# A change to a kernel

A Trainium2 kernel in raw Bass. Each change is traced through the code before it is run; then its result is given, and at the end why.

## The inputs

From the reference program:

~~~python
kernel_name = 'mk_rec_standalone_d1_rec_r8_f2e3e9'
_drawn_inputs = setup_inputs
def setup_inputs(seed: int=0):
    np.random.seed(seed)
    _w = jnp.asarray
    def _rec_inputs():
        import jax
        import jax.numpy as jnp
        _rk = jax.random.key(seed)
        r_sequence_ids = jax.random.randint(jax.random.fold_in(_rk, 1), (512, 200), 35, 109962, jnp.int32)
        return r_sequence_ids
    r_sequence_ids = _rec_inputs()
    def _L0_rec_setup():
        import jax, jax.numpy as jnp
        import numpy as np
        N_ITEMS = 12500
        HIDDEN = 512
        BATCH = 64
        SEQ = 200
        key = jax.random.key(seed)
        k1, k2, k3 = jax.random.split(key, 3)
        sequence_ids = jax.random.randint(k1, (BATCH, SEQ), 0, 13750, dtype=jnp.int64 if jax.config.jax_enable_x64 else jnp.int32)
        emb_table = jax.random.normal(k2, (N_ITEMS, HIDDEN), dtype=jnp.float32) * 0.02
        proj_w = jax.random.normal(k3, (HIDDEN, N_ITEMS), dtype=jnp.float32) * 0.02
        proj_b = jnp.zeros((N_ITEMS,), dtype=jnp.float32)
        return {'sequence_ids': sequence_ids, 'emb_table': emb_table, 'proj_w': proj_w, 'proj_b': proj_b}
    _L0_rec_all = _L0_rec_setup()
    _L0_rec_in = {k: v for k, v in _L0_rec_all.items() if k in ('emb_table', 'proj_w', 'proj_b')}
    del _L0_rec_all
    return {'r_sequence_ids': r_sequence_ids, 'L0_rec_emb_table': _L0_rec_in['emb_table'], 'L0_rec_proj_w': _L0_rec_in['proj_w'], 'L0_rec_proj_b': _L0_rec_in['proj_b']}
def setup_inputs(seed=0):
    import zlib
    import numpy as np
    out = dict(_drawn_inputs(seed))
    spreads = {'L0_rec_proj_b': (0.0, 0.1)}
    factors = {'L0_rec_emb_table': 2.919, 'L0_rec_proj_w': 2.915}
    for name, (base, spread) in spreads.items():
        noise = np.random.default_rng([zlib.crc32(name.encode()), seed]).standard_normal(out[name].shape)
        drawn = base * np.exp(spread * noise) if base else spread * noise
        out[name] = jnp.asarray(drawn.astype(out[name].dtype))
    for name, factor in factors.items():
        out[name] = (out[name] * factor).astype(out[name].dtype)
    return out
~~~

## The kernel

This version passes the check below. Parts that the changes do not touch are left out, as marked.

~~~python
from contextlib import ExitStack
import concourse.bass as bass
from concourse import mybir
ALU = mybir.AluOpType
ACT = mybir.ActivationFunctionType
AX = mybir.AxisListType
F32 = mybir.dt.float32
F32R = mybir.dt.float32r
I32 = mybir.dt.int32
U32 = mybir.dt.uint32
P = 128
PAIR = 2
SLOTS = 8
HALF = SLOTS // 2
LEFT, RIGHT, ALL = range(HALF), range(HALF, SLOTS), range(SLOTS)
RING = 5
LOW = 32
def build_program(nc, ids_dram, table_dram, weight_dram, bias_dram, out_dram):
    users, seq = ids_dram.shape
    items, hidden = table_dram.shape
    tiles = users // P
# ... lines 22 to 33 stand in the diff
        def ps(name, shape):
            return ctx.enter_context(nc.psum_tensor(name, shape, F32))
        def sem(name):
            return ctx.enter_context(nc.semaphore(name))
        ids = sb("ids", [P, tiles, seq], I32)
        keys = sb("keys", [P, tiles, seq], F32)
        top = sb("top", [P, tiles, SLOTS], F32)
        pick = sb("pick", [P, tiles, 2, SLOTS], I32)
        keep = sb("keep", [P, tiles, 2, SLOTS], F32)
        first = sb("first", [P, 2, SLOTS], F32)
        count = sb("count", [P, tiles], F32)
        denom = sb("denom", [P, tiles], F32)
        share = sb("share", [P, tiles], F32)
        most = sb("most", [1, tiles], F32)
        within = sb("within", [1, tiles], F32)
        most_up = sb("most_up", [1, tiles], I32)
# ... lines 50 to 59 stand in the diff
        w_hi = sb("w_hi", [P, RING, depth, chunk], F32R)
        w_lo = sb("w_lo", [P, RING, depth, chunk], F32R)
        out_sb = sb("out_sb", [P, RING, chunk], F32)
        bias_parts = sb("bias_parts", [P, steps, chunk], F32R)
        bias_flat = bias_parts[:, :, :].rearrange("p i n -> p (i n)")
# ... lines 65 to 73 stand in the diff
        out_ps = [ps(f"out_ps{b}", [P, chunk]) for b in range(RING)]
        user_ps = [ps(f"user_ps{t}", [P, depth, P]) for t in range(PAIR)]
        count_ps = ps("count_ps", [P, tiles * P])
        ids_landed = sem("ids_landed")
        bias_landed = sem("bias_landed")
        ramps_made = sem("ramps_made")
        keys_made = sem("keys_made")
        counted = sem("counted")
        count_steps = sem("count_steps")
        bias_cleared = sem("bias_cleared")
        pick_row_steps = sem("pick_row_steps")
        ident_made = sem("ident_made")
        bias_rounded = sem("bias_rounded")
        counts_turned = sem("counts_turned")
        rounds_ready = sem("rounds_ready")
        sorted_steps = [sem(f"sorted_steps{q}") for q in range(tiles)]
# ... lines 90 to 95 stand in the diff
        mean_turned = [sem(f"mean_turned{q}") for q in range(tiles)]
        user_hi_ready = [sem(f"user_hi_ready{q}") for q in range(tiles)]
        user_lo_ready = [sem(f"user_lo_ready{q}") for q in range(tiles)]
        w_landed = [sem(f"w_landed{j}") for j in range(RING)]
        w_hi_ready = [sem(f"w_hi_ready{j}") for j in range(RING)]
        w_lo_ready = [sem(f"w_lo_ready{j}") for j in range(RING)]
        out_summed = [sem(f"out_summed{b}") for b in range(RING)]
        out_copied = [sem(f"out_copied{b}") for b in range(RING)]
        out_stored = [sem(f"out_stored{b}") for b in range(RING)]
        bias_row_landed = sem("bias_row_landed")
        spreads_started = sem("spreads_started")
        bias_wide_ready = [sem(f"bias_wide_ready{j}") for j in range(RING)]
        w_view = weight_dram.rearrange("(k p) n -> p k n", p=P)
# ... lines 109 to 118 stand in the diff
            n = len(leg[0]) * j + t
            return n % RING, n // RING
        def place_first(leg, j, t):
            return j, t
        def uses(leg, i, before):
            return i * len(leg[0]) + (leg[1] + before)
        def columns(leg, i, j):
# ... lines 126 to 137 stand in the diff
        def _(sp):
# ... lines 139 to 149 stand in the diff
                sp.wait_ge(w_lo_ready[j], n)
                sp.dma_start(w_raw[:, j], w_view[:, :, columns(leg, i, j)]).then_inc(w_landed[j], 16)
            def load_bias(leg, i, m):
                if not (isinstance(m, int) and m == 0):
# ... lines 154 to 160 stand in the diff
            sp.wait_ge(mean_steps[tiles - 1], 1)
# ... lines 162 to 177 stand in the diff
                        rows[:, h, k, :], None, table_dram,
                        bass.IndirectOffsetOnAxis(pick[:, q, h, k:k + 1].bitcast(U32), 0),
                        bounds_check=items - 1, oob_is_err=False).then_inc(row_landed[q][h][k], 16)
# ... lines 181 to 211 stand in the diff
                pool.wait_ge(bias_row_landed, m * 16 + 16)
                for j in range(RING):
                    if last_leg is None:
                        pool.wait_ge(mean_steps[tiles - 1], 1)
                    else:
                        width = len(last_leg[0])
                        b, before = place(last_leg, j, width - 1)
                        pool.wait_ge(out_copied[b], uses(last_leg, last, before + 2 - width))
                    pool.sem_inc(spreads_started, 1)
                    pool.partition_broadcast(bias_wide[:, j, :], bias_row[:, j * chunk:(j + 1) * chunk]
                                             ).then_inc(bias_wide_ready[j], 1)
            def rest(q):
# ... lines 224 to 228 left out
                with pool.If(n_doubles[q] > 0):
# ... lines 230 to 233 left out
                    pool.wait_ge(rows_added[q], n_doubles[q] * (2 * SLOTS) + late_rounds * SLOTS)
                    pool.sem_inc(gathers_started, 1)
# ... lines 236 to 240 left out
            pool.wait_ge(rows_added[2], (late_rounds - 1) * SLOTS)
            start_round(3, half(3, 0), 0)
            gather(3, half(3, 0), ALL)
            pool.wait_ge(rows_added[2], n_halves[2] * HALF)
            pool.sem_inc(gathers_started, 1)
            start_round(3, half(3, 1), 0)
            gather(3, half(3, 1), ALL)
            for r in range(2, late_rounds - 1):
                start_round(3, half(3, r), r // 2)
                gather(3, half(3, r), ALL)
            rest(3)
# ... lines 252 to 260 stand in the diff
            pe.wait_ge(ident_made, 1)
            for q in range(tiles):
# ... lines 263 to 268 stand in the diff
                    mm = pe.transpose(user_ps[q % PAIR][:, k, :], acc[:, q % PAIR, 0, k * P:(k + 1) * P], ident[:, :])
                mm.then_inc(mean_turned[q], 1)
            def user_parts_ready(q):
                pe.wait_ge(user_hi_ready[q], 1)
                pe.wait_ge(user_lo_ready[q], 1)
            def project(leg, i, j, t, b, before):
# ... lines 275 to 277 left out
                pe.wait_ge(out_copied[b], uses(leg, i, before) + 1)
# ... lines 279 to 281 left out
                for k in range(depth):
                    hi, lo = user_hi[:, q, k, :], user_lo[:, q, k, :]
                    pe.matmul(out_ps[b][:, :], hi, w_hi[:, j, k, :], start=(not forth and k == 0), stop=False)
                    pe.matmul(out_ps[b][:, :], hi, w_lo[:, j, k, :], start=False, stop=False)
                    mm = pe.matmul(out_ps[b][:, :], lo, w_hi[:, j, k, :], start=False, stop=(k == depth - 1))
                mm.then_inc(out_summed[b], 1)
            def project_step(leg, i, turn=None):
                for j in range(RING):
                    if turn is not None and j == RING - 1:
# ... lines 291 to 317 stand in the diff
                act.sem_inc(out_copied[b], 1)
                act.sem_inc(out_stored[b], 16)
            def take_high(leg, i, j, where=place):
                if leg is None:
                    act.wait_ge(w_landed[j], 16)
                else:
                    act.wait_ge(w_landed[j], (i + (leg[2] + 1)) * 16 + 16)
                    b, before = where(leg, j, len(leg[0]) - 1)
                    act.wait_ge(out_summed[b], uses(leg, i, before) + 1)
                act.activation(w_hi[:, j], w_raw[:, j], ACT.Copy).then_inc(w_hi_ready[j], 1)
            def user_high(q):
                act.wait_ge(mean_turned[q], 1)
                act.activation(user_hi[:, q], user_ps[q % PAIR][:, :, :], ACT.Copy).then_inc(user_hi_ready[q], 1)
            def copy_out(leg, i, b, before):
                act.wait_ge(out_summed[b], uses(leg, i, before) + 1)
                act.wait_ge(out_stored[b], uses(leg, i, before) * 16 + 16)
                act.activation(out_sb[:, b, :], out_ps[b][:, :], ACT.Copy).then_inc(out_copied[b], 1)
            def store(leg, i, j, t, b, before):
                act.wait_ge(out_copied[b], uses(leg, i, before) + 2)
                q = leg[0][t]
                act.dma_start(out_dram[q * P:(q + 1) * P, columns(leg, i, j)], out_sb[:, b, :]
                              ).then_inc(out_stored[b], 16)
            def forth_step(leg, i, turned=None):
                width = len(leg[0])
                for j in range(RING):
# ... lines 343 to 349 stand in the diff
                        store(leg, i, j, t, *place(leg, j, t))
            def back_step(leg, i, more=True):
                for j in range(RING):
                    if more:
                        take_high(leg, i, j)
                    for t in range(len(leg[0])):
                        store(leg, i, j, t, *place(leg, j, t))
            act.wait_ge(bias_cleared, 1)
            act.wait_ge(bias_landed, 32)
            for lo in (0, LOW):
                act.activation(bias_parts[lo:lo + RING], bias_raw[lo:lo + RING], ACT.Copy).then_inc(bias_rounded, 1)
            for j in range(RING):
# ... lines 362 to 388 stand in the diff
        def _(dve):
            taken = [[0] for _ in range(tiles)]
            ROUND_STEPS = 3
            def step(q, ins):
                taken[q][0] += 1
                ins.then_inc(sorted_steps[q], 1)
            def settled(q, base=0):
                dve.wait_ge(sorted_steps[q], base + taken[q][0])
            def refill(q, h, base=0):
                dve.tensor_scalar(pick[:, q, h, :], top[:, q, :], -1.0, float(items), ALU.mult, ALU.add
                                  ).then_inc(picks_ready[q][h], 1)
                step(q, dve.match_replace(keys[:, q, :], top[:, q, :], keys[:, q, :], 0.0))
                settled(q, base)
                step(q, dve.tensor_scalar(keep[:, q, h, :], pick[:, q, h, :], float(items), None, ALU.is_lt))
                step(q, dve.max(top[:, q, :], keys[:, q, :]))
            def first_refill(q, h):
# ... lines 405 to 412 left out
                step(q, dve.max(top[:, q, :], keys[:, q, :]))
            def add_rows(q, h, used, r, slots, between={}):
                for k in slots:
                    row, weight, total = rows[:, h, k, :], keep[:, q, h, k:k + 1], acc[:, q % PAIR, k % 2, :]
                    dve.wait_ge(row_landed[q][h][k], 16 * used + 16)
                    if isinstance(r, int) and r == 0 and k < 2:
                        dve.tensor_scalar(total, row, weight, None, ALU.mult).then_inc(rows_added[q], 1)
                    else:
# ... lines 421 to 430 stand in the diff
            def add_round(q, h, used, r, between={}):
                if isinstance(r, int) and r == 0:
                    settled(q)
                add_rows(q, h, used, r, ALL, between)
                end_round(q, h, r)
            def take_low(n, j):
# ... lines 437 to 442 stand in the diff
                dve.wait_ge(mean_steps[q], 1)
                dve.tensor_scalar(total, total, share[:, q:q + 1], None, ALU.mult).then_inc(mean_steps[q], 1)
            def user_low(q):
                dve.wait_ge(user_hi_ready[q], 1)
                dve.tensor_tensor(user_lo[:, q], user_ps[q % PAIR][:, :, :], user_hi[:, q].bitcast(F32), ALU.subtract
# ... lines 448 to 453 left out
            step(0, dve.max(top[:, 0, :], keys[:, 0, :]))
            dve.wait_ge(keys_made, 2)
            dve.tensor_scalar(valid, keys[:, :, :], 0.0, None, ALU.is_gt).then_inc(counted, 1)
            first_refill(0, 0)
            first_refill(0, 1)
# ... lines 459 to 531 stand in the diff
            def half_round(q, r, part):
                add_rows(q, half(q, r), r // 2, r, (LEFT, RIGHT)[part])
                if part == 1:
                    end_round(q, half(q, r), r)
            def rest(q):
                last = late_rounds - 1
                add_rows(q, half(q, last), last // 2, last, LEFT)
                with dve.If(n_halves[q] > 2 * last + 1):
                    add_rows(q, half(q, last), last // 2, last, RIGHT)
                    end_round(q, half(q, last), last)
                with dve.If(n_doubles[q] > 0):
                    with dve.Fori(0, n_doubles[q]) as d:
                        for r in (late_rounds, late_rounds + 1):
                            add_round(q, half(q, r), d + r // 2, d * 2 + r)
                dve.wait_ge(rows_added[q], last * SLOTS + HALF)
# ... lines 547 to 553 stand in the diff
                refill(3, half(3, r))
# ... lines 555 to 575 stand in the diff
            mean(3)
            user_low(3)
            def add_bias(leg, i, m, j, b, before):
                dve.wait_ge(bias_wide_ready[j], m + 1)
                dve.wait_ge(out_stored[b], uses(leg, i, before) * 16 + 16)
                dve.wait_ge(out_summed[b], uses(leg, i, before) + 1)
                dve.tensor_tensor(out_sb[:, b, :], out_ps[b][:, :], bias_wide[:, j, :], ALU.add
                                  ).then_inc(out_copied[b], 1)
            def back_step(leg, i, m, more=True):
                for j in range(RING):
                    for t in range(len(leg[0])):
                        add_bias(leg, i, m, j, *place(leg, j, t))
                    if more:
# ... lines 589 to 597 stand in the diff
    from concourse.bass_utils import run_bass_kernel_spmd
    given = {"ids": r_sequence_ids, "table": L0_rec_emb_table, "weight": L0_rec_proj_w, "bias": L0_rec_proj_b}
    arrays = {f"{name}_dram": np.ascontiguousarray(a) for name, a in given.items()}
    nc = bacc.Bacc("TRN2", target_bir_lowering=False, num_devices=1)
    args = [nc.dram_tensor(name, a.shape, mybir.dt.from_np(a.dtype), kind="ExternalInput").ap()
            for name, a in arrays.items()]
# ... lines 604 to 608 left out
~~~

## The check

Each version is built for the chip and then run in the instruction-level simulator with its race detector on. The run must end, and the outputs must be finite and agree with the reference within bounds. A version can fail by a data race, a semaphore race, a deadlock, NaN or inf, wrong values, a read of memory that it has not written, or a refusal by the build. The simulator fills memory that was never written with NaN and refuses most reads of bytes that still belong to an earlier tile. The race detector takes semaphore waits and drains, with what follows from them, as order. Queue order serves between TensorE's matmuls and transposes, except in the row-tile case below; on another engine it does not order a compute instruction's write after an earlier compute instruction's read, whatever the distance. It also counts as data races, when nothing orders them, two engines on one PSUM bank and 32-partition quadrant, reads included; two matmuls from different row tiles of one tiling mode into one bank and quadrant; and two Pool instructions in which different Q7 cores both read or both write the same 16 partitions, the cores being counted from each operand's start partition. A wait on an engine's compute instruction covers its earlier compute instructions. Most reads of SBUF or PSUM bytes last written under another tensor's name are refused, padding included.

## Change 1, to the kernel above

~~~diff
--- before.py
+++ after.py
@@ -22,12 +22,12 @@
     depth = hidden // P
     chunk = items // (RING * RING)
     steps = items // (chunk * RING)
-    early = 3
-    late = steps - early
-    assert chunk * RING * steps == items and chunk <= 512 and chunk % 2 == 0 and tiles == 4 and steps == 5
-    first_rounds = 2
+    late = 2
+    middle = steps - 2 - late
+    assert chunk * RING * steps == items and chunk <= 512 and chunk % 2 == 0 and tiles == 4 and middle == 1
+    first_rounds = (3, 2)
     late_rounds = 5
-    assert max(first_rounds + 1, late_rounds) * SLOTS <= seq
+    assert max(first_rounds[0] + 1, late_rounds) * SLOTS <= seq
     with ExitStack() as ctx:
         def sb(name, shape, dt):
             return ctx.enter_context(nc.sbuf_tensor(name, shape, dt))
@@ -50,10 +50,10 @@
         halves = sb("halves", [1, tiles], I32)
         loops_up = sb("loops_up", [1, tiles], I32)
         loops = sb("loops", [1, tiles], I32)
-        left_added = sb("left_added", [1, 1], I32)
         valid = ids[:, :, :].bitcast(F32)
         rows = sb("rows", [P, 2, SLOTS, hidden], F32)
         acc = sb("acc", [P, PAIR, 2, hidden], F32)
+        diagonals = acc[:, 1, :, :].rearrange("p a n -> p (a n)").rearrange("p (k m) -> p k m", m=P)
         user_hi = sb("user_hi", [P, tiles, depth, P], F32R)
         user_lo = sb("user_lo", [P, tiles, depth, P], F32R)
         w_raw = sb("w_raw", [P, RING, depth, chunk], F32)
@@ -65,9 +65,11 @@
         bias_raw = out_sb[:, :, :]
         pick_row = sb("pick_row", [P, RING, P], F32R)
         ident = sb("ident", [P, P], F32)
-        ramp = acc[:, 0, :, :].rearrange("p a n -> p (a n)")[:, 0:RING * P].bitcast(I32)
-        pick_low = acc[:, 1, :, :].rearrange("p a n -> p (a n)")[:, 0:RING * P]
-        ramp_sq = acc[:, 1, :, :].rearrange("p a n -> p (a n)")[:, RING * P:RING * P + P].bitcast(I32)
+        share_diagonal = sb("share_diagonal", [P, P], F32)
+        room = w_raw[:, RING - 1, :, :].rearrange("p k n -> p (k n)")
+        ramp = room[:, 0:RING * P].bitcast(I32)
+        pick_low = room[:, RING * P:2 * RING * P]
+        ramp_sq = room[:, 2 * RING * P:(2 * RING + 1) * P].bitcast(I32)
         bias_wide = rows[:, 0, :, :].rearrange("p k n -> p (k n)")[:, 0:RING * chunk].rearrange(
             "p (j n) -> p j n", n=chunk)
         bias_row = rows[0:1, 1, :, :].rearrange("p k n -> p (k n)")[:, 0:RING * chunk]
@@ -90,6 +92,10 @@
         picks_ready = [[sem(f"picks_ready{q}_{h}") for h in range(2)] for q in range(tiles)]
         row_landed = [[[sem(f"row_landed{q}_{h}_{k}") for k in range(SLOTS)] for h in range(2)]
                       for q in range(tiles)]
+        acc_cleared = sem("acc_cleared")
+        diagonals_ready = sem("diagonals_ready")
+        share_diagonal_ready = sem("share_diagonal_ready")
+        rows_summed = sem("rows_summed")
         gathers_started = sem("gathers_started")
         rows_added = [sem(f"rows_added{q}") for q in range(tiles)]
         mean_steps = [sem(f"mean_steps{q}") for q in range(tiles)]
@@ -109,10 +115,13 @@
         bias_view = bias_dram.rearrange("(i j n) -> j i n", j=RING, n=chunk)
         bias_line = bias_dram.rearrange("(o n) -> o n", o=1)
         block = ctx.enter_context(nc.Block())
-        FORTH_EARLY = ((0, 1), 0, 0, 0, 1)
-        FORTH_LATE = ((0, 1, 2), 2 * early, early, early, 1)
-        BACK_LATE = ((3,), 2 * early + 3 * late, steps - 1, steps - 1, -1)
-        BACK_EARLY = ((2, 3), 2 * early + 4 * late, steps - 1 + late, early - 1, -1)
+        FIRST = ((0,), 0, 0, 0, 1)
+        SECOND = ((0, 1), 1, 1, 1, 1)
+        MIDDLE = ((0, 1), 3, 2, 2, 1)
+        LATE = ((0, 1, 2), 3 + 2 * middle, 2 + middle, 2 + middle, 1)
+        BACK_LATE = ((3,), 3 + 2 * middle + 3 * late, steps - 1, steps - 1, -1)
+        BACK_MIDDLE = ((2, 3), 3 + 2 * middle + 4 * late, steps - 1 + late, steps - 1 - late, -1)
+        BACK_FIRST = ((1, 2, 3), 5 + 4 * middle + 4 * late, 2 * steps - 2, 0, -1)
         all_uses = 4 * steps
         loads = steps - 1 + steps
         def place(leg, j, t):
@@ -126,12 +135,12 @@
             return bass.ds(i * (leg[4] * RING * chunk) + (leg[3] * RING + j) * chunk, chunk)
         def half(q, r):
             return (r + (q == 3)) % 2
-        least_halves = (2 * first_rounds + 1,) * PAIR + (2 * late_rounds - 1,) * (tiles - PAIR)
+        least_halves = tuple(2 * n + 1 for n in first_rounds) + (2 * late_rounds - 1,) * (tiles - PAIR)
         def load_counts(engine):
             n_halves = [engine.value_load(halves[0:1, q:q + 1], min_val=least_halves[q],
                                           max_val=seq // HALF if q < PAIR else 2 * late_rounds)
                         for q in range(tiles)]
-            n_doubles = [engine.value_load(loops[0:1, q:q + 1], min_val=2 if q < PAIR else 0,
+            n_doubles = [engine.value_load(loops[0:1, q:q + 1], min_val=(1, 2, 0, 0)[q],
                                            max_val=(seq // SLOTS + 1) // 2) for q in range(tiles)]
             return n_halves, n_doubles
         @block.sync
@@ -139,11 +148,14 @@
             sp.dma_start(ids[:, :, :], ids_dram.rearrange("(t p) s -> p t s", p=P)).then_inc(ids_landed, 16)
             sp.dma_start(bias_raw[0:RING], bias_view).then_inc(bias_landed, 16)
             sp.dma_start(bias_raw[LOW:LOW + RING], bias_view).then_inc(bias_landed, 16)
-            after = ((0, 0, 0, 1), (0, 1, 0, 1), (0, 0, 0, 2), (0, 0, 3, 2), (1, 0, 0, 1))
+            after = ((0, 0, 0, 1), (0, 1, 0, 1), (0, 0, 0, 2), (0, 0, 6, 2), (1, 0, 0, 1))
             for j in range(RING):
                 q, h, k, used = after[j]
                 sp.wait_ge(row_landed[q][h][k], 16 * used)
-                sp.dma_start(w_raw[:, j], w_view[:, :, columns(FORTH_EARLY, 0, j)]).then_inc(w_landed[j], 16)
+                if j == RING - 1:
+                    sp.wait_ge(ident_made, 1)
+                    sp.wait_ge(pick_row_steps, 2)
+                sp.dma_start(w_raw[:, j], w_view[:, :, columns(FIRST, 0, j)]).then_inc(w_landed[j], 16)
             def load(leg, i, j):
                 n = i + leg[2]
                 sp.wait_ge(w_hi_ready[j], n)
@@ -154,7 +166,7 @@
                     sp.wait_ge(bias_wide_ready[RING - 1], m)
                 at = columns(leg, i, 0)
                 sp.dma_start(bias_row, bias_line[:, bass.ds(at.start, RING * chunk)]).then_inc(bias_row_landed, 16)
-            for leg, first_step, end in ((FORTH_EARLY, 1, early), (FORTH_LATE, 0, late), (BACK_LATE, 1, late)):
+            for leg, first_step, end in ((SECOND, 0, 1 + middle), (LATE, 0, late), (BACK_LATE, 1, late)):
                 with sp.Fori(first_step, end) as i:
                     for j in range(RING):
                         load(leg, i, j)
@@ -162,16 +174,16 @@
             load_bias(BACK_LATE, 0, 0)
             with sp.Fori(1, late) as i:
                 load_bias(BACK_LATE, i, i)
-            with sp.Fori(0, early) as i:
-                load_bias(BACK_EARLY, i, i + late)
-                for j in range(RING):
-                    load(BACK_EARLY, i, j)
+            with sp.Fori(0, 2 + middle) as i:
+                load_bias(BACK_MIDDLE, i, i + late)
+                for j in range(RING):
+                    load(BACK_MIDDLE, i, j)
         @block.gpsimd
         def _(pool):
-            pool.memset(bias_parts[:, :, :].bitcast(F32), 0.0).then_inc(bias_cleared, 1)
             pool.iota(ramp_sq, [[-1, P]], base=0, channel_multiplier=1).then_inc(ramps_made, 1)
             pool.iota(ramp.rearrange("p (j m) -> p j m", m=P), [[-1, RING], [0, P]], base=0,
                       channel_multiplier=1).then_inc(ramps_made, 1)
+            pool.memset(bias_parts[:, :, :].bitcast(F32), 0.0).then_inc(bias_cleared, 1)
             def gather(q, h, slots):
                 for k in slots:
                     pool.indirect_dma_start(
@@ -181,31 +193,41 @@
             def start_round(q, h, used):
                 pool.wait_ge(picks_ready[q][h], used + 1)
                 pool.sem_inc(gathers_started, 1)
-            for q in range(PAIR):
-                for h in range(first_rounds):
-                    start_round(q, h, 0)
-                    if q == 1 and h == 0:
-                        pool.wait_ge(rows_added[0], pool.value_load(left_added[:, :], min_val=SLOTS, max_val=seq))
-                        pool.sem_inc(gathers_started, 1)
-                        gather(q, h, LEFT)
-                        pool.wait_ge(rows_added[0], n_halves[0] * HALF)
-                        pool.sem_inc(gathers_started, 1)
-                        gather(q, h, RIGHT)
-                    else:
-                        gather(q, h, ALL)
-                if q == 0:
-                    pool.wait_ge(rounds_ready, 3)
-                    n_halves, n_doubles = load_counts(pool)
-                with pool.Fori(1, n_doubles[q]) as d:
-                    start_round(q, 0, d)
-                    gather(q, 0, LEFT)
-                    with pool.If(n_halves[q] > d * 4 + 1):
-                        gather(q, 0, RIGHT)
-                        with pool.If(n_halves[q] > d * 4 + 2):
-                            start_round(q, 1, d)
-                            gather(q, 1, LEFT)
-                            with pool.If(n_halves[q] > d * 4 + 3):
-                                gather(q, 1, RIGHT)
+            for r in range(first_rounds[0]):
+                start_round(0, r % 2, r // 2)
+                gather(0, r % 2, ALL)
+            pool.wait_ge(rounds_ready, 2)
+            n_halves, n_doubles = load_counts(pool)
+            with pool.Fori(0, n_doubles[0]) as d:
+                start_round(0, 1, d + 1)
+                gather(0, 1, LEFT)
+                with pool.If(n_halves[0] > d * 4 + 7):
+                    gather(0, 1, RIGHT)
+                    with pool.If(n_halves[0] > d * 4 + 8):
+                        start_round(0, 0, d + 2)
+                        gather(0, 0, LEFT)
+                        with pool.If(n_halves[0] > d * 4 + 9):
+                            gather(0, 0, RIGHT)
+            pool.wait_ge(rows_summed, first_rounds[0] * SLOTS)
+            with pool.If(n_halves[0] > 2 * (first_rounds[0] + 1)):
+                pool.wait_ge(rows_added[0], n_halves[0] * HALF)
+                pool.sem_inc(gathers_started, 1)
+            start_round(1, 0, 0)
+            gather(1, 0, ALL)
+            pool.wait_ge(rows_added[0], n_halves[0] * HALF)
+            pool.sem_inc(gathers_started, 1)
+            start_round(1, 1, 0)
+            gather(1, 1, ALL)
+            with pool.Fori(1, n_doubles[1]) as d:
+                start_round(1, 0, d)
+                gather(1, 0, LEFT)
+                with pool.If(n_halves[1] > d * 4 + 1):
+                    gather(1, 0, RIGHT)
+                    with pool.If(n_halves[1] > d * 4 + 2):
+                        start_round(1, 1, d)
+                        gather(1, 1, LEFT)
+                        with pool.If(n_halves[1] > d * 4 + 3):
+                            gather(1, 1, RIGHT)
             pool.wait_ge(rows_added[1], n_halves[1] * HALF)
             pool.sem_inc(gathers_started, 1)
             def spread_bias(leg, i, m, last_leg, last):
@@ -252,9 +274,9 @@
             spread_bias(BACK_LATE, 0, 0, None, None)
             with pool.Fori(1, late) as i:
                 spread_bias(BACK_LATE, i, i, BACK_LATE, i)
-            spread_bias(BACK_EARLY, 0, late, BACK_LATE, late)
-            with pool.Fori(1, early) as i:
-                spread_bias(BACK_EARLY, i, i + late, BACK_EARLY, i)
+            spread_bias(BACK_MIDDLE, 0, late, BACK_LATE, late)
+            with pool.Fori(1, 2 + middle) as i:
+                spread_bias(BACK_MIDDLE, i, i + late, BACK_MIDDLE, i)
         @block.tensor
         def _(pe):
             pe.wait_ge(counted, 2)
@@ -263,6 +285,20 @@
                 mm = pe.matmul(count_ps[0:1, q * P:(q + 1) * P], count[:, q:q + 1], ident[:, :],
                                start=True, stop=True)
             mm.then_inc(counts_turned, 1)
+            for r in range(first_rounds[0]):
+                for n in ALL:
+                    pe.wait_ge(row_landed[0][r % 2][n], 16 * (r // 2) + 16)
+                    pe.wait_ge(diagonals_ready, r * SLOTS + n + 1)
+                    for k in range(depth):
+                        mm = pe.matmul(user_ps[0][:, k, :], rows[:, r % 2, n, k * P:(k + 1) * P], diagonals[:, n, :],
+                                       start=(r == 0 and n == 0 and k == 0), stop=False)
+                    mm.then_inc(rows_summed, 1)
+            pe.wait_ge(share_diagonal_ready, 1)
+            pe.wait_ge(mean_steps[0], 1)
+            for k in range(depth):
+                mm = pe.matmul(user_ps[0][:, k, :], acc[:, 0, 0, k * P:(k + 1) * P], share_diagonal[:, :],
+                               start=False, stop=(k == depth - 1))
+            mm.then_inc(mean_turned[0], 1)
             def turn_mean(q):
                 pe.wait_ge(mean_steps[q], 2)
                 for k in range(depth):
@@ -291,27 +327,26 @@
                         turn_mean(turn)
                     for t in range(len(leg[0])):
                         project(leg, i, j, t, *place(leg, j, t))
-            turn_mean(0)
             pe.wait_ge(bias_rounded, 3)
             pe.wait_ge(pick_row_steps, 2)
-            for t in range(PAIR):
-                if t > 0:
-                    turn_mean(t)
-                user_parts_ready(t)
-                for j in range(RING):
-                    project(FORTH_EARLY, 0, j, t, *place_first(FORTH_EARLY, j, t))
-            with pe.Fori(1, early - 1) as i:
-                project_step(FORTH_EARLY, i)
-            project_step(FORTH_EARLY, early - 1, turn=2)
+            user_parts_ready(0)
+            for leg, t in ((FIRST, 0), (SECOND, 0), (SECOND, 1)):
+                if t == 1:
+                    turn_mean(1)
+                    user_parts_ready(1)
+                for j in range(RING):
+                    project(leg, 0, j, t, *place_first(leg, j, t))
+            project_step(MIDDLE, 0, turn=2)
             user_parts_ready(2)
             with pe.Fori(0, late - 1) as i:
-                project_step(FORTH_LATE, i)
-            project_step(FORTH_LATE, late - 1, turn=3)
+                project_step(LATE, i)
+            project_step(LATE, late - 1, turn=3)
             user_parts_ready(3)
             with pe.Fori(0, late) as i:
                 project_step(BACK_LATE, i)
-            with pe.Fori(0, early) as i:
-                project_step(BACK_EARLY, i)
+            with pe.Fori(0, 1 + middle) as i:
+                project_step(BACK_MIDDLE, i)
+            project_step(BACK_FIRST, 0)
         @block.scalar
         def _(act):
             for b in range(RING):
@@ -343,7 +378,7 @@
                     if turned is not None and j == RING - 1:
                         user_high(turned)
                     for t in range(width):
-                        if t == width - 1 and not (leg is FORTH_LATE and turned is not None):
+                        if t == width - 1 and not (leg is LATE and turned is not None):
                             take_high(leg, i, j)
                         copy_out(leg, i, *place(leg, j, t))
                     for t in range(width):
@@ -362,27 +397,25 @@
                 take_high(None, 0, j)
             act.wait_ge(bias_rounded, 3)
             user_high(0)
-            for t in range(PAIR):
-                if t > 0:
-                    user_high(t)
-                for j in range(RING):
-                    if t == PAIR - 1:
-                        take_high(FORTH_EARLY, 0, j, place_first)
-                    copy_out(FORTH_EARLY, 0, *place_first(FORTH_EARLY, j, t))
+            for leg, t in ((FIRST, 0), (SECOND, 0), (SECOND, 1)):
+                if t == 1:
+                    user_high(1)
+                for j in range(RING):
+                    if t == len(leg[0]) - 1:
+                        take_high(leg, 0, j, place_first)
+                    copy_out(leg, 0, *place_first(leg, j, t))
                     if j > 0:
-                        store(FORTH_EARLY, 0, j - 1, t, *place_first(FORTH_EARLY, j - 1, t))
-                store(FORTH_EARLY, 0, RING - 1, t, *place_first(FORTH_EARLY, RING - 1, t))
-            with act.Fori(1, early - 1) as i:
-                forth_step(FORTH_EARLY, i)
-            forth_step(FORTH_EARLY, early - 1, turned=2)
+                        store(leg, 0, j - 1, t, *place_first(leg, j - 1, t))
+                store(leg, 0, RING - 1, t, *place_first(leg, RING - 1, t))
+            forth_step(MIDDLE, 0, turned=2)
             with act.Fori(0, late - 1) as i:
-                forth_step(FORTH_LATE, i)
-            forth_step(FORTH_LATE, late - 1, turned=3)
+                forth_step(LATE, i)
+            forth_step(LATE, late - 1, turned=3)
             with act.Fori(0, late) as i:
                 back_step(BACK_LATE, i)
-            with act.Fori(0, early - 1) as i:
-                back_step(BACK_EARLY, i)
-            back_step(BACK_EARLY, early - 1, more=False)
+            with act.Fori(0, 1 + middle) as i:
+                back_step(BACK_MIDDLE, i)
+            back_step(BACK_FIRST, 0, more=False)
             for b in range(RING):
                 act.wait_ge(out_stored[b], 16 * all_uses + 16)
         @block.vector
@@ -421,10 +454,10 @@
                         dve.wait_ge(rows_added[q], SLOTS * r + k - 1)
                         dve.scalar_tensor_tensor(out=total, in0=row, scalar=weight, in1=total,
                                                  op0=ALU.mult, op1=ALU.add).then_inc(rows_added[q], 1)
-                    for j in between.get(k, ()):
-                        take_low(0, j)
-            def end_round(q, h, r):
-                dve.wait_ge(rows_added[q], SLOTS * r + SLOTS)
+                    for n, j in between.get(k, ()):
+                        take_low(n, j)
+            def end_round(q, h, r, used=None):
+                dve.wait_ge(used or rows_added[q], SLOTS * r + SLOTS)
                 settled(q, r * ROUND_STEPS)
                 refill(q, h, r * ROUND_STEPS)
                 taken[q][0] -= ROUND_STEPS
@@ -437,6 +470,13 @@
                 dve.wait_ge(w_hi_ready[j], n + 1)
                 dve.tensor_tensor(w_lo[:, j], w_raw[:, j], w_hi[:, j].bitcast(F32), ALU.subtract
                                   ).then_inc(w_lo_ready[j], 1)
+            def make_diagonals(r):
+                settled(0, max(r - 1, 0) * ROUND_STEPS)
+                for k in ALL:
+                    if r > 0:
+                        dve.wait_ge(rows_summed, SLOTS * (r - 1) + k + 1)
+                    dve.tensor_scalar(diagonals[:, k, :], ident[:, :], keep[:, 0, r % 2, k:k + 1], share[:, 0:1],
+                                      ALU.mult, ALU.mult).then_inc(diagonals_ready, 1)
             def mean(q):
                 total = acc[:, q % PAIR, 0, :]
                 dve.tensor_tensor(total, total, acc[:, q % PAIR, 1, :], ALU.add).then_inc(mean_steps[q], 1)
@@ -459,73 +499,94 @@
             dve.tensor_reduce(count[:, :], valid, AX.X, ALU.add).then_inc(counted, 1)
             dve.wait_ge(ramps_made, 2)
             dve.tensor_scalar(ident[:, :], ramp_sq, 0.0, None, ALU.is_equal).then_inc(ident_made, 1)
+            dve.wait_ge(counted, 2)
+            dve.tensor_scalar(denom[:, :], count[:, :], 1.0, None, ALU.max).then_inc(count_steps, 1)
             dve.tensor_scalar(pick_low, ramp, float(LOW), None, ALU.is_equal).then_inc(pick_row_steps, 1)
-            for q in (1, 2):
-                step(q, dve.max(top[:, q, :], keys[:, q, :]))
+            dve.wait_ge(count_steps, 1)
+            dve.reciprocal(share[:, :], denom[:, :]).then_inc(count_steps, 1)
+            dve.memset(acc[:, 0, :, :], 0.0).then_inc(acc_cleared, 1)
+            dve.wait_ge(count_steps, 2)
+            dve.wait_ge(ident_made, 1)
+            make_diagonals(0)
             dve.wait_ge(pick_row_steps, 1)
             dve.scalar_tensor_tensor(out=pick_row[:, :, :].rearrange("p j m -> p (j m)"), in0=ramp, scalar=0.0,
                                      in1=pick_low, op0=ALU.is_equal, op1=ALU.add).then_inc(pick_row_steps, 1)
-            for r in range(2):
-                for q in (1, 2):
-                    settled(q)
-                    refill(q, half(q, r))
-            dve.wait_ge(counted, 2)
-            dve.tensor_scalar(denom[:, :], count[:, :], 1.0, None, ALU.max).then_inc(count_steps, 1)
-            dve.wait_ge(count_steps, 1)
-            dve.reciprocal(share[:, :], denom[:, :]).then_inc(count_steps, 1)
+            dve.tensor_scalar(share_diagonal[:, :], ident[:, :], share[:, 0:1], None, ALU.mult
+                              ).then_inc(share_diagonal_ready, 1)
             dve.wait_ge(counts_turned, 1)
             dve.tensor_reduce(most[:, :], count_ps[0:1, :].rearrange("o (q u) -> o q u", q=tiles), AX.X, ALU.max
                               ).then_inc(count_steps, 1)
             dve.wait_ge(count_steps, 3)
-            pair, others = slice(0, PAIR), slice(PAIR, tiles)
-            pair_least, least = ((least_halves[q] - 1) * HALF + 1.0 for q in (0, PAIR))
+            others = slice(PAIR, tiles)
+            least = [(n - 1) * HALF + 1.0 for n in least_halves]
             whole = float(late_rounds * SLOTS)
-            dve.tensor_scalar(within[:, pair], most[:, pair], pair_least, None, ALU.max).then_inc(count_steps, 1)
-            dve.tensor_scalar(within[:, others], most[:, others], least, whole, ALU.max, ALU.min
+            for q in range(PAIR):
+                dve.tensor_scalar(within[:, q:q + 1], most[:, q:q + 1], least[q], None, ALU.max).then_inc(count_steps, 1)
+            dve.tensor_scalar(within[:, others], most[:, others], least[PAIR], whole, ALU.max, ALU.min
                               ).then_inc(count_steps, 1)
             dve.tensor_scalar(loops_up[:, others], most[:, others], whole, 2 * SLOTS - 1 - whole, ALU.max, ALU.add
                               ).then_inc(count_steps, 1)
-            dve.wait_ge(count_steps, 5)
+            dve.wait_ge(count_steps, 7)
             dve.tensor_scalar(most_up[:, :], within[:, :], HALF - 1.0, None, ALU.add).then_inc(count_steps, 1)
-            dve.tensor_scalar(loops_up[:, pair], within[:, pair], 2 * SLOTS - 1.0, None, ALU.add
-                              ).then_inc(count_steps, 1)
-            dve.wait_ge(count_steps, 8)
+            for q, before in ((0, first_rounds[0] * SLOTS), (1, 0)):
+                dve.tensor_scalar(loops_up[:, q:q + 1], within[:, q:q + 1], 2 * SLOTS - 1.0 - before, None, ALU.add
+                                  ).then_inc(count_steps, 1)
+            dve.wait_ge(count_steps, 10)
             for to, up, part in ((halves, most_up, HALF), (loops, loops_up, 2 * SLOTS)):
                 dve.tensor_scalar(to[:, :], up[:, :], part.bit_length() - 1, None, ALU.logical_shift_right
                                   ).then_inc(rounds_ready, 1)
-            dve.wait_ge(rounds_ready, 2)
-            dve.tensor_scalar(left_added[:, :], loops[:, 0:1], 2.0 * SLOTS, float(HALF - 2 * SLOTS), ALU.mult, ALU.add
-                              ).then_inc(rounds_ready, 1)
-            dve.wait_ge(pick_row_steps, 2)
-            add_round(0, 0, 0, 0)
+            make_diagonals(1)
+            end_round(0, 0, 0, rows_summed)
+            step(1, dve.max(top[:, 1, :], keys[:, 1, :]))
+            for r in range(2):
+                settled(1)
+                refill(1, r)
             dve.wait_ge(bias_rounded, 2)
             low = slice(LOW, LOW + RING)
             dve.tensor_tensor(bias_parts[low], bias_raw[low], bias_parts[low].bitcast(F32), ALU.subtract
                               ).then_inc(bias_rounded, 1)
-            dve.wait_ge(rounds_ready, 3)
+            take_low(0, 0)
+            make_diagonals(2)
+            end_round(0, 1, 1, rows_summed)
+            dve.wait_ge(rounds_ready, 2)
             n_halves, n_doubles = load_counts(dve)
-            add_round(0, 1, 0, 1, {3: [0]})
-            def add_doubles(q):
-                with dve.Fori(1, n_doubles[q]) as d:
-                    add_rows(q, 0, d, d * 2, LEFT)
-                    with dve.If(n_halves[q] > d * 4 + 1):
-                        add_rows(q, 0, d, d * 2, RIGHT)
-                        end_round(q, 0, d * 2)
-                        with dve.If(n_halves[q] > d * 4 + 2):
-                            add_rows(q, 1, d, d * 2 + 1, LEFT)
-                            with dve.If(n_halves[q] > d * 4 + 3):
-                                add_rows(q, 1, d, d * 2 + 1, RIGHT)
-                                end_round(q, 1, d * 2 + 1)
-            add_doubles(0)
+            take_low(0, 1)
+            take_low(0, 2)
+            end_round(0, 0, 2, rows_summed)
+            dve.sem_inc(rows_added[0], first_rounds[0] * SLOTS)
+            dve.wait_ge(acc_cleared, 1)
+            with dve.Fori(0, n_doubles[0]) as d:
+                add_rows(0, 1, d + 1, d * 2 + 3, LEFT)
+                with dve.If(n_halves[0] > d * 4 + 7):
+                    add_rows(0, 1, d + 1, d * 2 + 3, RIGHT)
+                    end_round(0, 1, d * 2 + 3)
+                    with dve.If(n_halves[0] > d * 4 + 8):
+                        add_rows(0, 0, d + 2, d * 2 + 4, LEFT)
+                        with dve.If(n_halves[0] > d * 4 + 9):
+                            add_rows(0, 0, d + 2, d * 2 + 4, RIGHT)
+                            end_round(0, 0, d * 2 + 4)
             dve.wait_ge(rows_added[0], n_halves[0] * HALF)
-            mean(0)
+            dve.tensor_tensor(acc[:, 0, 0, :], acc[:, 0, 0, :], acc[:, 0, 1, :], ALU.add).then_inc(mean_steps[0], 1)
             settled(1)
             add_rows(1, 0, 0, 0, range(0, 3))
             user_low(0)
-            add_rows(1, 0, 0, 0, range(3, SLOTS), {4: [1], 7: [2]})
+            add_rows(1, 0, 0, 0, range(3, SLOTS), {3: [(0, 3)], 5: [(0, 4)], 7: [(1, 0)]})
             end_round(1, 0, 0)
-            add_round(1, 1, 0, 1, {2: [3], 6: [4]})
-            add_doubles(1)
+            add_round(1, 1, 0, 1, {1: [(1, 1)], 3: [(1, 2)], 5: [(1, 3)], 7: [(1, 4)]})
+            with dve.Fori(1, n_doubles[1]) as d:
+                add_rows(1, 0, d, d * 2, LEFT)
+                with dve.If(n_halves[1] > d * 4 + 1):
+                    add_rows(1, 0, d, d * 2, RIGHT)
+                    end_round(1, 0, d * 2)
+                    with dve.If(n_halves[1] > d * 4 + 2):
+                        add_rows(1, 1, d, d * 2 + 1, LEFT)
+                        with dve.If(n_halves[1] > d * 4 + 3):
+                            add_rows(1, 1, d, d * 2 + 1, RIGHT)
+                            end_round(1, 1, d * 2 + 1)
+            step(2, dve.max(top[:, 2, :], keys[:, 2, :]))
+            for r in range(2):
+                settled(2)
+                refill(2, half(2, r))
             dve.wait_ge(rows_added[1], n_halves[1] * HALF)
             mean(1)
             user_low(1)
@@ -547,7 +608,7 @@
             for j in range(RING):
                 if j < RING - 1:
                     half_round(2, j // 2, j % 2)
-                take_low(1, j)
+                take_low(2, j)
             step(3, dve.max(top[:, 3, :], keys[:, 3, :]))
             for r in range(2):
                 settled(3)
@@ -555,21 +616,14 @@
             for j in range(RING):
                 if j < RING - 1:
                     half_round(2, 2 + j // 2, j % 2)
-                take_low(2, j)
+                take_low(3, j)
             rest(2)
             mean(2)
-            take_low(3, 0)
-            take_low(3, 1)
-            half_round(3, 0, 0)
-            take_low(3, 2)
-            half_round(3, 0, 1)
-            take_low(3, 3)
             user_low(2)
-            take_low(3, 4)
             for j in range(RING):
-                if j < RING - 1:
-                    half_round(3, 1 + j // 2, j % 2)
+                half_round(3, j // 2, j % 2)
                 take_low(4, j)
+            half_round(3, 2, 1)
             half_round(3, 3, 0)
             half_round(3, 3, 1)
             rest(3)
@@ -589,9 +643,9 @@
                         take_low(i + (leg[2] + 1), j)
             with dve.Fori(0, late) as i:
                 back_step(BACK_LATE, i, i)
-            with dve.Fori(0, early - 1) as i:
-                back_step(BACK_EARLY, i, i + late)
-            back_step(BACK_EARLY, early - 1, steps - 1, more=False)
+            with dve.Fori(0, 1 + middle) as i:
+                back_step(BACK_MIDDLE, i, i + late)
+            back_step(BACK_FIRST, 0, steps - 1, more=False)
 def kernel(r_sequence_ids, L0_rec_emb_table, L0_rec_proj_w, L0_rec_proj_b):
     import numpy as np
     import concourse.bacc as bacc
~~~

### Trace

1. The hunks, in order.
   - Constants: late=2, middle=1, first_rounds=(3,2).
   - Views: `left_added` goes. `diagonals` lies over acc[:,1]. ramp, pick_low and ramp_sq move into w_raw[:,4]. `share_diagonal` is new.
   - Semaphores: acc_cleared, diagonals_ready, share_diagonal_ready and rows_summed.
   - Legs become FIRST, SECOND, MIDDLE, LATE, BACK_LATE, BACK_MIDDLE, BACK_FIRST.
   - SP: new gates before w_raw[4], new load loops.
   - Pool: iotas before the memset, tile 0 gathers rewritten, spreads renamed.
   - PE: tile 0 rows summed into user_ps[0] by diagonal matmuls, new project sequence.
   - ACT: matching sequence.
   - DVE: make_diagonals, count arithmetic, tile 0 loop, and a new order of take_low, mean and user_low.

2. Space. With hidden 512, depth 4 and chunk 500, the bytes per partition are: three w tensors 120000, rows 32768, acc 8192, user_hi and user_lo 16384, out_sb 10000, bias_parts 10000, pick_row 2560, ident 512, ids and keys 6400, share_diagonal 512. That is 207328, plus under 1 KiB for the small printed tensors. The Trainium skill puts usable SBUF at about 208 KiB, or 212992, so the printed tensors fit.

3. Scratch in w_raw[4]: 11 * 128 = 1408 floats against 2000. The load of j=4 overwrites it. Are the readers done? ident reads ramp_sq and increments `ident_made`; pick_row reads ramp and pick_low and makes the second `pick_row_steps`. SP waits for both, and the DVE reads had waited `ramps_made` 2. Closed.

4. Diagonal matmuls. user_ps[0] is 4*128*4 = 2048 bytes, one bank. `start` is set only for r=0, n=0, k=0. The Trainium skill's PSUM page says this clears the written bits of the whole bank, so k=1..3 overwrite first and add later. rows.T @ diagonal gives the transposed, weighted row, so the layout agrees with user_hi. count_ps, the two user_ps and five out_ps make 8 banks.

5. Reuse of diagonals. make_diagonals(1) waits rows_summed >= k+1, the count the PE reaches once it has used diagonal k of round 0. Round 2 waits 8+k+1. `end_round(0, 0, 2, rows_summed)` waits 24 before tile 1 writes acc[:,1]. The keep of round 0 is rewritten only after rows_summed 8; sorted_steps runs 9, 12, 15. These orders hold.

6. Tile 0 counts. within >= 25 gives halves >= 7 and loops = (25-9)>>4 = 1. At d=0, round 3 uses h=1, picks_ready[0][1] >= 2 and row_landed 32; rows_added starts at 24, and k=0 waits 23 with acc_cleared. A user count of 41 gives loops 2 and halves 11, so d=1 begins round 5. count_steps reaches 7 before the first wait (denom, reciprocal, most, two within, two for others) and 10 before the second. The totals match n_halves * 4.

7. Legs. Use offsets are 0, 1, 3, 5, 11, 13, 17; the last leg makes uses 17, 18, 19, and all_uses is 20. User 0 gets steps 0..4; user 1 gets 1, 2, 3, 4, 0; user 2 gets 3, 4, 2, 1, 0; user 3 gets 4, 3, 2, 1, 0. SP's loads run 0..8, with BACK_MIDDLE at i=2 giving step 0. Each output is covered once.

8. First waits across engines. w_raw[4] waits for row_landed[1][0][0], which Pool issues once tile 0's rounds are summed, and DVE reaches that with no need of w_raw[4]. user_low(0) precedes take_low(0,3), and take_low(1,0) needs FIRST's j=0 product, which needs w_lo(0,0) and user_lo(0), both earlier on DVE. That stretch advances.

9. SECOND. take_low(1,·) ends before tile 1's loop. PE runs SECOND t=0, then turn_mean(1); DVE's mean(1) and user_low(1) come before take_low(2,·). ACT's `take_high(SECOND, 0, j)` waits out_summed[j] >= 3, from t=1. No cycle here.

10. MIDDLE, load 3. Does DVE's order still suit the turn of tile 2? DVE issues:
   - `half_round(2, 2 + j // 2, j % 2)` and `take_low(3, j)` for j=0..4,
   - then `rest(2)`, `mean(2)`, `user_low(2)`.

   take_low(3,4) begins with `dve.wait_ge(w_hi_ready[j], n + 1)`, so w_hi_ready[4] >= 4. The increments of w_hi_ready[4] are: initial 1, FIRST 2, SECOND 3, MIDDLE 4. The fourth is therefore `take_high(MIDDLE, 0, 4)`.

11. ACT reaches that in `forth_step(MIDDLE, 0, turned=2)`. At j == RING - 1 it first runs `user_high(turned)`, whose wait is `act.wait_ge(mean_turned[q], 1)` with q=2. Even past that, take_high needs out_summed for (j=4, t=1): n = 9, bank 4, before 1, so uses 4 and count 5.

12. On PE, `project_step(MIDDLE, 0, turn=2)` at j=4 calls `turn_mean(turn)` before it projects j=4. turn_mean(2) is the source of mean_turned[2] and waits `pe.wait_ge(mean_steps[q], 2)`. Only DVE's mean(2) increments mean_steps[2], and it stands after take_low(3,4).

13. Could another increment open the ring? mean(2) has one call, after rest(2). w_hi_ready[4] gets its fourth increment only from MIDDLE, and ACT is in order. The removed order had rest(2), mean(2), take_low(3,0..3), user_low(2) and only then `take_low(3, 4)`, which kept mean(2) ahead of the wait. The ring is DVE take_low(3,4), ACT user_high(2), PE turn_mean(2), DVE mean(2), and no data value changes it.

14. Remaining places. In BACK_MIDDLE, the Pool spread at i=2 waits 17+before, which is i=1's last use plus the seed; DVE's bias counts m+1 reach 5. take_low(4,·) comes after user_low(2), so it adds no second cycle.

15. Weighing: no race or bad read was found before this point, and the ring in steps 10 to 13 closes on every schedule. The forecast is a hang with DVE stopped at take_low(3,4), ACT at user_high(2) and PE at turn_mean(2).

Verdict before the run: it deadlocks (chance of passing: 3 in 100).

### Result

The version deadlocked.

~~~text
DeadlockException: Deadlock detected!
simulate(): machine quiescent with 15 timeline(s) still parked — deadlock:
  Core 0: DVE waits for ACT, ACT waits for PE, PE waits for DVE.
  The program has branches, so an instruction said to be still to come may never run.
  Core 0: DVE is stuck at I-3986 (TensorTensor, kernel.py:471): w_hi_ready4 (Sem222) is 3 and must be >= 4. ACT I-2838 (Activation, kernel.py:362) would add 1, but comes 4 instructions after I-2832, where ACT is stuck; 3 more instructions would add to it.
  Core 0: ACT is stuck at I-2832 (Activation, kernel.py:365): mean_turned2 (Sem203) is 0 and must be >= 1. PE I-1638 (Matmult, kernel.py:305) would add 1, but comes 3 instructions after I-1635, where PE is stuck.
  Core 0: PE is stuck at I-1635 (Matmult, kernel.py:305): mean_steps2 (Sem199) is 0 and must be >= 2. DVE I-4162 (TensorTensor,
~~~

## Trying a fix

Steps 10 to 13 found this ring. DVE I-3986, w_hi_ready4 3 of 4, is take_low(3,4); ACT I-2832, mean_turned2 0, is user_high(2); PE I-1635, mean_steps2 0 of 2, is turn_mean(2). The last sentence is cut. mean(2) must precede take_low(3,4).

~~~diff
--- before.py
+++ after.py
@@ -614,11 +614,11 @@
                 settled(3)
                 refill(3, half(3, r))
-            for j in range(RING):
-                if j < RING - 1:
-                    half_round(2, 2 + j // 2, j % 2)
+            for j in range(RING - 1):
+                half_round(2, 2 + j // 2, j % 2)
                 take_low(3, j)
             rest(2)
             mean(2)
             user_low(2)
+            take_low(3, RING - 1)
             for j in range(RING):
                 half_round(3, j // 2, j % 2)
~~~

mean(2) now needs only take_low(3,0) to take_low(3,3), whose MIDDLE take_high calls precede user_high(2) on ACT and need only load 2 on PE. take_low(3,4) follows user_low(2) and still precedes every take_low(4,j), so the counts stay the same. LATE's turn of tile 3 has no such ring, since take_low(4,j) needs only LATE's first step. The deadlock may have hidden a race or wrong values in the backward legs, but their printed counts agree. Chance of passing: 87 in 100.

The patched version passed the check.

The run confirms that the ring is gone and that no hidden fault stops the simulator; the patched version was not run on a chip. The patch cures the fault and gives up only the place of load 3's last low part ahead of `rest(2)`. The forecast's "mean(2) now needs only take_low(3,0) to take_low(3,3)" is false: `rest(2)` also waits for tile 2's rows. No printed line shows another place to mend.

## Why change 1 failed

The rule is read from the code: each engine meets its waits in stream order, so a wait hangs for good if the increment it needs lies behind another engine's wait that leads back to work placed after it. Before change 1, `rest(2)` and `mean(2)` stood ahead of every `take_low(3, ...)`, which protected these lines. The Trainium skill's page on debugging hangs lists an unsatisfiable set of semaphore waits as a cause, so a chip would hang too (not run).

The trace in hindsight. Steps 10 to 13 decided it. Two of the trace's phrases are false. Step 10 lists `half_round(2, 2 + j // 2, j % 2)` for j=0..4, but `if j < RING - 1:` runs it only for j=0..3; this does not touch the ring. The other is step 6's "reaches 7 before the first wait". `count_steps` is first waited for at 1, then 2 and 3; the wait for 7 is the fourth and for 10 the fifth. The totals 7 and 10 are right. Step 5's "9, 12, 15" rests partly on left-out lines of `first_refill`. The failing run settles that DVE gets past steps 8 and 9 to `take_low(3, 4)`. Step 14 and the later legs lay beyond that stop; the patched version ran through them and passed, so no second fault showed there.

To carry over. When the order of work on one engine is rearranged, follow each moved semaphore wait through the other engines' streams and check that the increment it needs does not depend on work now placed after it.
